# A change to a kernel

A Trainium2 kernel in raw Bass. Each change is traced through the code before it is run; then its result is given, and at the end why.

## The inputs

From the reference program:

~~~python
kernel_name = 'mk_seq_postln_d1_jaxref_r4_234f24'
~~~

The reference program's inputs, by name, type and shape:

~~~text
L0_attn_x: float32 [8, 512, 256]
L0_attn_Wq: float32 [256, 256]
L0_attn_Wk: float32 [256, 256]
L0_attn_Wv: float32 [256, 512]
L0_attn_Wg: float32 [256, 512]
L0_attn_Wo: float32 [512, 256]
L0_attn_gn_weight: float32 [128]
L0_ffn_w_gate: int32 [768, 256]
L0_ffn_w_up: int32 [768, 256]
L0_ffn_w_down: int32 [256, 768]
~~~

## The kernel

This version passes the check below. Parts that the changes do not touch are left out, as marked.

~~~python
from contextlib import ExitStack
import numpy as np
import concourse.bass as bass
from concourse import mybir
F32 = mybir.dt.float32
F32R = mybir.dt.float32r
I32 = mybir.dt.int32
ALU = mybir.AluOpType
ACT = mybir.ActivationFunctionType
P = 128
D = 256
KD = D // P
# ... lines 13 to 20 left out
TS = SEQ // P
# ... lines 22 to 24 left out
X1T_LAG, DOWN_LAG = 3, 6
WARM_UP = 8
FFN_LAG = 4
NATURAL = 2 * TS
FFN_PARTS = 6
PACKED = NATURAL + 1
# ... lines 31 to 52 left out
def build_block(nc, xT, x, w_proj, w_o, gn, w_ffn, rope, rope_by_row, out, k_rows, x1_rows):
    tokens = x.shape[0]
    NT = tokens // P
    NSEQ = NT // TS
    LAST = NT + DOWN_LAG + 2
    with ExitStack() as ctx:
# ... lines 59 to 165 left out
        qk_done, v_done, g_done = sem("qk_done"), sem("v_done"), sem("g_done")
        rot_parts, rotated = sem("rot_parts"), sem("rotated")
        k_parts, q_cosines = sem("k_parts"), sem("q_cosines")
# ... lines 169 to 173 left out
        v_copied, g_gated = sem("v_copied"), sem("g_gated")
        scores_done, masked = sem("scores_done"), sem("masked")
        o_done, state_done = sem("o_done"), sem("state_done")
        state_half, state_kept = sem("state_half"), sem("state_kept")
        update_done, mid_kept, next_kept, recalled = sem("update_done"), sem("mid_kept"), sem("next_kept"), sem("recalled")
        squared, ms_ready, rms_ready, y_ready = sem("squared"), sem("ms_ready"), sem("rms_ready"), sem("y_ready")
        yT_done, yT_high, yT_split = sem("yT_done"), sem("yT_high"), sem("yT_split")
        wo_done, z1_ready, z1_stats, z1_moments = sem("wo_done"), sem("z1_ready"), sem("z1_stats"), sem("z1_moments")
# ... lines 182 to 188 left out
        down_done, z2_ready, z2_stats, z2_moments = sem("down_done"), sem("z2_ready"), sem("z2_stats"), sem("z2_moments")
# ... lines 190 to 195 left out
        def at(n, lag):
            s = n + lag
            return s, s // TS, s % TS
# ... lines 199 to 261 left out
        def natural(s):
            return isinstance(s, int) and s < NATURAL
# ... lines 264 to 279 left out
        def g_bank(s, t):
            if s >= PACKED:
                return packed_rows(s, 4)
            return b_ffn[0] if is_slot(s, 0) else row_bank(t, 3)
        def wo_bank(s, t):
            n = s - 2
            if n + 3 >= NT:
                return b_rows[LAST_ROWS["out", n]]
            return packed_rows(n + 3, 2) if n + 3 > PACKED else row_bank(t, 4)
        def down_bank(s, t):
            n = s - DOWN_LAG
            if n + 7 >= NT:
                return b_rows[LAST_ROWS["down", n]]
            return packed_rows(n + 7, 0) if n + 7 >= PACKED else row_bank(t + 1, 1)
        def x1_bank(s, t):
            return b_head[0] if isinstance(s, int) and s >= NT else b_ffn[(3 * t) % 2]
        def back(q, t, lag):
# ... lines 297 to 305 stand in the diff
            (NT + 3, 0): 1, (NT + 3, 2): 0}
        block = ctx.enter_context(nc.Block())
        @block.sync
        def _(sp):
            def load_xT(pair, ring):
                sp.dma_start(xT_raw[:, ring], xT[bass.ds(pair * P, P), :].rearrange("p (k n) -> p k n", k=KD)).then_inc(xT_in[ring], 16)
            def load_x(pair, ring):
                rows = x[bass.ds(pair * 2 * P, 2 * P), :].rearrange("(a p) d -> p a d", p=P)
                sp.dma_start(x_sb[:, 2 * ring:2 * ring + 2, :], rows).then_inc(x_in[ring], 16)
            def load_w_proj(c):
                for k in range(KD):
                    sp.dma_start(wp_raw[:, c, k], w_proj[c, k]).then_inc(wp_in[KD * c + k], 16)
            load_xT(0, 0)
            load_w_proj(0)
            load_w_proj(1)
            load_w_proj(2)
            sp.dma_start(rope_sb[:, 0], rope[0]).then_inc(rope_in[0], 16)
# ... lines 323 to 339 left out
            def slot(s, q, t):
# ... lines 341 to 349 left out
                if t % 2 == 0 and exists(m) and (not isinstance(s, int) or m + 4 < NT):
                    qm, tm = back(q, t, 3)
                    sp.wait_ge(z1_ready, m + 1)
# ... lines 353 to 364 left out
            def move_k(n):
                sp.wait_ge(scores_done, n)
# ... lines 367 to 399 left out
        def _(pe):
# ... lines 401 to 409 left out
            row_stages = [(0, v_copied), (DOWN_LAG + 1, z2_ready), (0, rot_parts), (0, g_gated), (2, z1_ready)]
            first_row_stages = [row_stages[2], row_stages[1], row_stages[0], *row_stages[3:]]
            turn_stages = [(2, yT_split), (0, qkT_kept)]
            def split_product(dst, stat, mov, begun=False, more=False, last_waits=None):
                n = len(stat)
                for i in range(n):
# ... lines 416 to 418 left out
                    for j, (a, b) in enumerate(passes):
                        if last_waits and i == n - 1 and j == len(passes) - 1:
                            last_waits()
                        mm = pe.matmul(dst, a, b, start=(i == 0 and j == 0 and not begun),
                                       stop=(i == n - 1 and j == len(passes) - 1 and not more),
                                   skip_group_check=begun or more)
# ... lines 425 to 448 left out
            def project(s, q, t, c, done):
# ... lines 450 to 460 left out
                elif without_down(s):
                    if c == 0 and s > 1:
                        pe.wait_ge(g_gated, s)
                    if c == 1 and exists(s - 3):
                        pe.wait_ge(z1_ready, s - 2)
                    elif c == 1:
                        pe.wait_ge(rot_parts, s)
                    if c == 2:
                        pe.wait_ge(v_copied, s + 1)
                elif s >= PACKED and c == 1:
                    pe.wait_ge(rot_parts, s + 1)
                    if has_q(s, t):
                        pe.wait_ge(k_parts, s - NATURAL + 1)
                elif s == PACKED:
                    pe.wait_ge(z2_ready, s - 6)
                elif s > PACKED:
                    pe.wait_ge(z1_ready, s - 2)
# ... lines 478 to 492 left out
                elif is_slot(s, 1) and c == 1:
                    split_product(dst[:], stat[:1], mov[:1], more=True)
                    turn_qk(0, 0, 0)
                    mm = split_product(dst[:], stat[1:], mov[1:], begun=True)
# ... lines 497 to 506 left out
            def keys_and_queries(s, q, t, last_waits=None):
# ... lines 508 to 511 left out
                if s > PACKED:
                    pe.wait_ge(g_gated, s)
                elif s == PACKED:
                    pe.wait_ge(z1_ready, s - 2)
# ... lines 516 to 522 left out
                if has_q(s, t):
                    mm = query_block(dst, *q_block(t), None if is_slot(s, NATURAL) else last_waits)
                mm.then_inc(qk_done, 1)
                if is_slot(s, NATURAL):
                    pe.wait_ge(qkT_kept, s)
                    query_block(b_turn, 0, 0, last_waits).then_inc(q_first_done, 1)
            def free_heads(s, q, t):
# ... lines 530 to 544 left out
                if tn < TS - 1:
                    pe.wait_ge(v_copied, n + 1)
# ... lines 547 to 550 left out
            def recall_and_score(s, q, t):
# ... lines 552 to 556 left out
                if exists(n):
# ... lines 558 to 569 left out
                    mm.then_inc(scores_done, 1)
            def turn_x1(s, q, t):
                n, tn = s - X1T_LAG, back(q, t, X1T_LAG)[1]
# ... lines 573 to 588 left out
            def retain(s, q, t):
# ... lines 590 to 593 left out
                pe.wait_ge(v_copied, n + 1)
# ... lines 595 to 616 left out
            def turn_y(s, q, t):
                n = s - 2
                if exists(n):
                    pe.wait_ge(y_ready, n + 1)
                    if n + 3 > PACKED:
                        if n + 3 == PACKED + 1 or n + 3 >= NT:
                            pe.wait_ge(qkT_kept, turned_before(n + 3) + (1 if n + 3 >= NT else 0))
                        pe.wait_ge(yT_split, n)
                    else:
                        wait_bank(s, 0, turn_stages)
                    if is_slot(s, NATURAL):
                        pe.wait_ge(q_first_copied, 1)
                    for h in range(H):
                        dst = b_turn[:, h * P:(h + 1) * P]
                        if chunked(n) and h % 2:
                            dst = turned(dst)
                        mm = pe.transpose(dst, y[:, h * P:(h + 1) * P], ident[:])
                    mm.then_inc(yT_done, 1)
            def heads_ready(s):
# ... lines 636 to 641 left out
                pe.wait_ge(v_copied, n + 1)
# ... lines 643 to 653 left out
            def recall(m):
                for a in range(2):
                    if a == 0 and m % TS == 0:
                        continue
                    kept = states[:, m % 2] if a == 0 else state_mid
                    for h in range(H):
                        mm = pe.matmul(o_of(m, h)[out_rows(h, a)], queries(m, h, a), kept[half(h), h // 2],
                                       start=h < 2, stop=False, skip_group_check=True)
                return mm
            def retain_chunks(m):
                for h in range(H):
                    for a in range(2):
                        mm = pe.matmul(o_of(m, h)[out_rows(h, a)], attn[half(a), h, 0:CHUNK],
                                       v_sb[half(a), m % 2, h * DV:(h + 1) * DV],
                                       start=False, stop=True, skip_group_check=True)
                mm.then_inc(o_done, 1)
            def heads(s):
                n, m = s - 1, s - 2
                if m >= CHUNKED:
                    recall(m)
# ... lines 674 to 678 left out
                mm.then_inc(scores_done, 1)
# ... lines 680 to 686 left out
                mm.then_inc(update_done, 1)
                if m >= CHUNKED:
                    pe.wait_ge(scores_done, n + 1)
                    retain_chunks(m)
            def last_recalls():
                n = NT - 1
                def recall_beside_scores(a):
                    for c in range(H // 2):
                        for i in range(2):
                            h = 2 * c + a
                            pe.matmul(o_of(n, h)[half(i)], queries(n, h, i), states[half(h), n % 2, c],
                                      start=a == 0 and c == 0, stop=False, skip_group_check=True)
                            h = 2 * c + 1 - a
                            q = qT[half(h), n // 2 % 2, c, (n % 2) * P:(n % 2 + 1) * P]
                            mm = pe.matmul(scores_of(n, h)[half(i)], qkT[half(h), 2 + c, half(i)], q,
                                           start=a == 0 and c == 0, stop=True, skip_group_check=True)
# ... lines 703 to 712 stand in the diff
                pe.wait_ge(masked, n + 1)
                for h in range(H):
                    mm = pe.matmul(o_of(n, h), attn[:, h, :], v_sb[:, n % 2, h * DV:(h + 1) * DV],
                                   start=False, stop=True, skip_group_check=True)
                mm.then_inc(o_done, 1)
            def gate_up_block(s, q, t, j, wide, last_waits=None):
                if not ffn_slot(s):
                    return
                f, ring = s - FFN_LAG, ((t - FFN_LAG) // 2) % 2
                hb, dst = 3 * (t % 2) + j, b_ffn[ffn_at(s, j)]
                if j == 0 or s >= NT - 1:
                    behind = 2 if s < NT - 1 or t % 2 == 0 or s == NT - 1 and dst is x1_bank(s, t) else 3
                    behind = 3 if moved_x1(s - 3) else behind
                    pe.wait_ge(x1T_split, s - behind)
                if s < PACKED:
                    if j == 0 and t > 0:
                        pe.wait_ge(state_half, halves_to(s - 1, q, t - 1))
                elif j == 0 and s < NT and t > 0:
                    pe.wait_ge(next_kept, nexts_to(s - 1))
                bb, jb = ffn_before(s, j)
                if ffn_slot(bb):
                    pe.wait_ge(h_ready[jb], bb - FFN_LAG + 1)
                mov = [(x1T_hi[:, ring, k, :], x1T_lo[:, ring, k, :]) for k in range(KD)]
                for kind in range(2):
                    stat = [(gate_up(wf_hi, k, kind, hb), gate_up(wf_lo, k, kind, hb) if wide else None)
                            for k in range(KD)]
                    mm = split_product(dst[:, kind * 256:(kind + 1) * 256], stat, mov,
                                       last_waits=last_waits if kind == 1 else None)
                mm.then_inc(ffn_done[j], 1)
            def attention_out(s, q, t, free=None, last_waits=None):
                n = s - 2
                if exists(n):
                    pe.wait_ge(yT_split, n + 1)
                    if is_slot(s, 2):
                        pe.wait_ge(wo_split, 1)
                    if without_down(s):
                        pe.wait_ge(rot_parts, s + 1)
                    elif free:
                        pe.wait_ge(*free)
                    elif n + 3 > PACKED:
                        pe.wait_ge(z2_ready, n - 3)
                    else:
                        wait_bank(s, 4, first_row_stages if natural(s) else row_stages)
                    stat = [(yT_hi[:, h * P:(h + 1) * P], yT_lo[:, h * P:(h + 1) * P]) for h in range(H)]
                    mov = [(wo_hi[:, h, :], wo_lo[:, h, :]) for h in range(H)]
                    split_product(wo_bank(s, t)[:, 0:D], stat, mov, last_waits=last_waits).then_inc(wo_done, 1)
            def down(s, q, t, wide, parts=(0, 1, 2), free=None, begun=False, more=False):
                n = s - DOWN_LAG
                if not exists(n):
                    return
                ring, at = ((t - DOWN_LAG) // 2) % 2, (t % 2) * P
                if not begun:
                    if free:
                        pe.wait_ge(*free)
                    else:
                        wait_bank(s + 1, 1, row_stages)
                for i, j in enumerate(parts):
                    pe.wait_ge(h_split[j], s - FFN_LAG if t % 2 == 0 else s - FFN_LAG - 1)
                    stat = [(h_hi[:, ring, hb, at:at + P], h_lo[:, ring, hb, at:at + P]) for hb in (j, 3 + j)]
                    mov = [(down_w(wf_hi, hb), down_w(wf_lo, hb) if wide else None) for hb in (j, 3 + j)]
                    mm = split_product(down_bank(s, t)[:, 0:D], stat, mov, begun or i > 0, more or i < len(parts) - 1)
                if not more:
                    mm.then_inc(down_done, 1)
# ... lines 776 to 782 left out
            def first_projection(s, q, t):
                if natural(s):
                    project(s, q, t, 0, qk_done)
                else:
                    project(s, q, t, 1, v_done)
            def to_projections(s, q, t, wide):
                q1, t1 = q, t - 1
                gate_up_block(s - 1, q1, t1, 1, wide)
                down(s - 1, q1, t1, wide)
                if natural(s) and not is_slot(s, FFN_LAG + 1):
                    project(s, q, t, 1, v_done)
# ... lines 794 to 796 left out
                if gate_first(s, t):
                    gate_up_block(s - 1, q1, t1, 2, wide)
                    keys_and_queries(s, q, t, heads_free)
                else:
                    gate_up_block(s - 1, q1, t1, 2, wide, None if natural(s) else heads_free)
# ... lines 802 to 804 left out
                turn_y(s, q, t)
                project(s, q, t, 2, g_done)
            def to_outputs(s, q, t):
                if isinstance(s, int) and s <= FFN_LAG:
                    retain(s, q, t)
                    attention_out(s, q, t)
                else:
                    attention_out(s, q, t)
# ... lines 813 to 815 left out
            def slot(s, q, t, wide):
                if is_slot(s, FFN_LAG + 1):
                    gate_up_block(s - 1, q, t - 1, 0, wide)
                else:
                    first_projection(s, q, t)
                to_projections(s, q, t, wide)
                gate_up_block(s, q, t, 0, wide)
                to_outputs(s, q, t)
            def packed_slot(s, wide):
                q, t = s // TS, s % TS
                ready = lambda: heads_ready(s)
                down(*at(s - 7, DOWN_LAG), wide, free=(g_gated, s) if s == PACKED else (v_copied, s))
                if s > PACKED:
                    gate_up_block(*at(s, -1), 0, wide)
                gate_up_block(*at(s, -1), 1, wide)
                if s > PACKED:
                    turn_y(*at(s - 3, 2))
                keys_and_queries(s, q, t)
                gate_up_block(*at(s, -1), 2, wide, ready if s == PACKED else None)
                if s > PACKED:
                    attention_out(*at(s - 3, 2), last_waits=ready)
                heads(s)
                project(s, q, t, 1, v_done)
                project(s, q, t, 2, g_done)
                turn_x1(s, q, t)
# ... lines 841 to 861 stand in the diff
                turn_y(*at(NT - 1, 2))
                gate_up_block(*at(NT + 1, 0), 0, wide)
                gate_up_block(*at(NT, 0), 1, wide)
                attention_out(*at(NT - 1, 2), free=(z2_ready, NT - 5))
                gate_up_block(*at(NT, 0), 2, wide)
                down(*at(NT - 5, DOWN_LAG), wide, (2,), free=(z1_ready, NT - 1), more=True)
# ... lines 868 to 875 stand in the diff
                gate_up_block(*at(NT + 3, 0), 1, wide)
                down(*at(NT - 4, DOWN_LAG), wide, (1,), begun=True, more=True)
# ... lines 878 to 886 stand in the diff
                down(*at(NT - 2, DOWN_LAG), wide, (0,), begun=True, more=True)
                down(*at(NT - 2, DOWN_LAG), wide, (2,), begun=True)
                down(*at(NT - 1, DOWN_LAG), wide, (2,), free=(z2_ready, NT - 2), more=True)
                down(*at(NT - 1, DOWN_LAG), wide, (0,), begun=True, more=True)
                down(*at(NT - 1, DOWN_LAG), wide, (1,), begun=True)
            def rest(wide):
                for s in range(FFN_LAG + 1, PACKED):
                    slot(s, s // TS, s % TS, wide)
                for s in range(PACKED, NT):
                    packed_slot(s, wide)
                drain(wide)
            pe.wait_ge(ones_filled, 1)
            warm(WARM_UP)
            pe.wait_ge(consts, 1)
            for s in range(FFN_LAG + 1):
                first_projection(s, s // TS, s % TS)
                to_projections(s, s // TS, s % TS, False)
# ... lines 904 to 907 left out
            project(s, s // TS, s % TS, 1, v_done)
# ... lines 909 to 915 left out
        def _(act):
            def split_xT(s, q, t):
                ring, at = t // 2, (t % 2) * P
                act.wait_ge(xT_in[ring], 16 * (q + 1))
                if exists(s - 4):
                    act.wait_ge(g_done, s - 3)
                act.copy(xT_hi[:, ring, :, at:at + P], xT_raw[:, ring, :, at:at + P]).then_inc(xT_high, 1)
            def keep_qk(s, q, t):
                n = s - 1
                if exists(n) and not moved(n):
                    act.wait_ge(qkT_done, turned_before(n) + 1)
                    if exists(n - 1):
                        act.wait_ge(scores_done, n)
                    first = 0 if natural(n) else 2
                    act.copy(qkT[:, first:4], b_turn[:, first * P:512].rearrange("p (b n) -> p b n", n=P)).then_inc(
                        qkT_kept, 1)
            def turn_quarters(dst, src, a):
                low, high = slice(a * DK, a * DK + DK // 2), slice(a * DK + DK // 2, (a + 1) * DK)
                act.copy(dst[low], src[high, 0:256])
                return act.copy(dst[high], src[low, 0:256])
# ... lines 936 to 944 stand in the diff
            def copy_first_q():
                act.wait_ge(q_first_done, 1)
                act.copy(q_first[:], b_turn[:, 0:256]).then_inc(q_first_copied, 1)
            def turn_first_q():
                act.wait_ge(q_first_copied, 1)
                turn_quarters(q_first_turn, q_first, 0)
                turn_quarters(q_first_turn, q_first, 1).then_inc(q_first_turned, 1)
            def copy_v(s, q, t):
                if exists(s):
                    act.wait_ge(v_done, s + 1)
                    if exists(s - 2):
                        act.wait_ge(o_done, s - 1)
                        if s < PACKED:
                            act.wait_ge(state_done, states_to(*back(q, t, 2)))
                    act.copy(v_sb[:, t % 2], v_bank(s, t)[:]).then_inc(v_copied, 1)
            def split_x1T(s, q, t):
                n = s - X1T_LAG
                if exists(n):
                    ring, at = ((t - 3) // 2) % 2, ((t - 3) % 2) * P
                    if moved_x1(n):
                        act.wait_ge(x1_moved, x1_moves(n))
                    else:
                        act.wait_ge(x1T_done, x1_turns(n) + 1)
                    if exists(n - 4):
                        act.wait_ge(ffn_done[2], n - 2 if (t - 3) % 2 == 0 else n - 3)
                    src = x1T_raw if moved_x1(n) else x1_bank(s, t)[:, 0:KD * P].rearrange("p (k n) -> p k n", k=KD)
                    act.copy(x1T_hi[:, ring, :, at:at + P], src).then_inc(x1T_high, 1)
            def gate_v(s, q, t):
                if exists(s):
                    act.wait_ge(g_done, s + 1)
                    if exists(s - 4):
                        act.wait_ge(y_ready, s - 3)
                    if not chunked(s):
                        act.activation(g_sb[:, t], g_bank(s, t)[:], ACT.Silu).then_inc(g_gated, 1)
# ... lines 979 to 984 left out
                    last.then_inc(g_gated, 1)
            def split_y(s, q, t):
                n = s - 2
                if exists(n):
                    act.wait_ge(yT_done, n + 1)
                    if exists(n - 1):
                        act.wait_ge(wo_done, n)
                    act.copy(yT_hi[:], b_turn[:]).then_inc(yT_high, 1)
            def mean_squares(s, q, t):
                n, tn = s - 1, back(q, t, 1)[1]
                if exists(n):
                    act.wait_ge(o_done, n + 1)
                    if exists(n - 2):
                        act.wait_ge(ms_ready, n - 1)
                    for h in range(H):
                        if h > 0 or exists(n - 1):
                            act.wait_ge(squared, 4 * n + h)
                        act.activation(sq[:], o_of(n, h), ACT.Square, scale=float(DV) ** -0.5,
                                       accum_out=ms[:, tn % 2, h:h + 1]).then_inc(squared, 1)
            def gate(s, t, j):
                if not ffn_slot(s):
                    return
                u, f = ffn_at(s, j), s - FFN_LAG
                act.wait_ge(ffn_done[j], f + 1)
                bb, jb = ffn_before(s, j)
                if ffn_slot(bb):
                    act.wait_ge(h_ready[jb], bb - FFN_LAG + 1)
                act.activation(act_g[:, u], b_ffn[u][:, 0:256], ACT.Silu, scale=SCALE).then_inc(silu_done[j], 1)
# ... lines 1013 to 1039 left out
            def steady_slot(s, q, t):
                prev = (s - 1, *back(q, t, 1))
                mean_squares(*prev)
                keep_qk(s, q, t)
                copy_v(s, q, t)
                gate(s - 1, t - 1, 1)
# ... lines 1046 to 1048 left out
                gate(s - 1, t - 1, 2)
# ... lines 1050 to 1052 left out
                split_x1T(s, q, t)
                split_y(s, q, t)
# ... lines 1055 to 1057 left out
                gate(s, t, 0)
                turn_first_q()
            def packed_slot(s):
                q, t = s // TS, s % TS
                b, tb = s - 1, (s - 1) % TS
                if s == PACKED:
                    mean_squares(*at(s - 2, 1))
                else:
                    if not moved_x1(s - 4):
                        split_x1T(*at(s - 4, X1T_LAG))
                    gate_v(*at(s, -1))
                if exists(s + 3):
                    split_xT(*at(s, 3))
                keep_qk(s, q, t)
                if s > PACKED:
                    gate(b, tb, 0)
                gate(b, tb, 1)
                if s > PACKED:
# ... lines 1076 to 1084 stand in the diff
                if s > PACKED:
                    mean_squares(*at(s - 2, 1))
                copy_v(s, q, t)
            def early_slot(s, q, t):
                prev = (s - 1, *back(q, t, 1))
                if s == 0:
                    copy_v(s, q, t)
                    gate_v(s, q, t)
                    split_xT(s + 2, *back(q, t, -2))
                    act.wait_ge(consts, 1)
                    act.copy(causal_chunk[half(0)], causal[half(0), 0:CHUNK])
                    act.copy(causal_chunk[half(1)], causal[half(1), CHUNK:P]).then_inc(chunk_filled, 1)
                    return
                keep_qk(s, q, t)
                if s == 4:
                    sum_low_ffn(2)
                split_xT(s + 2, *back(q, t, -2))
# ... lines 1102 to 1106 left out
                split_x1T(s, q, t)
                split_y(s, q, t)
# ... lines 1109 to 1113 left out
                mean_squares(s, q, t)
# ... lines 1115 to 1120 left out
            def first_ffn_slot(s, q, t):
                keep_qk(s, q, t)
                copy_v(s, q, t)
                gate(s - 1, t - 1, 0)
                split_xT(s + 2, *back(q, t, -2))
                gate(s - 1, t - 1, 1)
                split_h(s - 1, t - 1, 0)
                gate(s - 1, t - 1, 2)
                split_h(s - 1, t - 1, 1)
                split_x1T(s, q, t)
                split_y(s, q, t)
                split_h(s - 1, t - 1, 2)
                gate_v(s, q, t)
                gate(s, t, 0)
            def slot(s, q, t, ahead):
# ... lines 1136 to 1139 left out
                if s <= FFN_LAG:
                    early_slot(s, q, t)
                    return
                if s == FFN_LAG + 1:
                    first_ffn_slot(s, q, t)
                    return
                mean_squares(*prev)
                keep_qk(s, q, t)
                gate(s - 1, t - 1, 1)
                split_h(s - 1, t - 1, 0)
                split_h(s - 1, t - 1, 1)
                split_xT(s + 2, *back(q, t, -2))
                copy_v(s, q, t)
                gate(s - 1, t - 1, 2)
                split_x1T(s, q, t)
                split_y(s, q, t)
                split_h(s - 1, t - 1, 2)
# ... lines 1157 to 1167 stand in the diff
                mean_squares(*at(NT - 2, 1))
                gate(NT - 1, 3, 0)
                split_h(NT - 1, 3, 0)
                mean_squares(*at(NT - 1, 1))
                split_x1T(*at(NT - 3, X1T_LAG))
                split_y(*at(NT - 2, 2))
                gate(NT, 0, 0)
                split_h(NT, 0, 0)
                split_y(*at(NT - 1, 2))
                gate(NT + 1, 1, 0)
                gate(NT, 0, 1)
                split_h(NT + 1, 1, 0)
                split_h(NT, 0, 1)
                gate(NT, 0, 2)
                split_x1T(*at(NT - 2, X1T_LAG))
                split_h(NT, 0, 2)
                gate(NT + 1, 1, 1)
                gate(NT + 1, 1, 2)
                split_x1T(*at(NT - 1, X1T_LAG))
                split_h(NT + 1, 1, 1)
                split_h(NT + 1, 1, 2)
                gate(NT + 2, 2, 1)
                gate(NT + 3, 3, 1)
                split_h(NT + 2, 2, 1)
                split_h(NT + 3, 3, 1)
                gate(NT + 2, 2, 2)
                gate(NT + 2, 2, 0)
                split_h(NT + 2, 2, 2)
                split_h(NT + 2, 2, 0)
                gate(NT + 3, 3, 0)
                gate(NT + 3, 3, 2)
# ... lines 1199 to 1213 left out
        def _(dve):
# ... lines 1215 to 1241 left out
            def rotate_cos(s, q, t):
                if exists(s):
                    dve.wait_ge(qk_done, s + 1)
# ... lines 1245 to 1268 left out
            def rotate_k(s, q, t):
                if exists(s):
                    dve.wait_ge(qk_done, s + 1)
                    dve.wait_ge(rotated, s)
                    if not is_slot(s, NATURAL):
# ... lines 1274 to 1280 left out
            def rotate_q(s, q, t):
                if exists(s) and has_q(s, t):
                    pair, block = q_block(t)
                    if is_slot(s, NATURAL) or is_slot(s, NATURAL + 1):
                        dve.wait_ge(rope_q_in[pair], 16)
                    dve.wait_ge(z2_stats, s - DOWN_LAG)
                    dve.tensor_tensor(rot_c[:, 0:256], qk_bank(s, t)[:, 0:256], rope_q[:, pair, block, 0],
                                      ALU.mult).then_inc(q_cosines, 1)
            def sum_k(s, q, t):
                if exists(s):
                    if has_q(s, t):
                        dve.wait_ge(k_parts, s - NATURAL + 1)
# ... lines 1293 to 1310 left out
            def finish_q(s, q, t):
                if not natural(s) and has_q(s, t):
# ... lines 1313 to 1316 left out
                    dve.wait_ge(q_parts, 1 if is_slot(s, NATURAL) else s - 6)
                    if not (isinstance(s, int) and s < NATURAL + 3):
                        dve.wait_ge(scores_done, s - 1 if t % 2 else s - 2)
# ... lines 1320 to 1328 left out
            def packed_rotate_q(s, q, t):
                if has_q(s, t):
                    pair, block = q_block(t)
                    dve.wait_ge(qk_done, s + 1)
                    if s == PACKED:
                        dve.wait_ge(rope_q_in[pair], 16)
                    dve.wait_ge(q_rotated, s - 7)
                    dve.tensor_tensor(rot_c[:, 0:256], qk_bank(s, t)[:, 0:256], rope_q[:, pair, block, 0],
                                      ALU.mult).then_inc(q_cosines, 1)
            def packed_rotate_k(s, q, t):
                dve.wait_ge(qk_done, s + 1)
# ... lines 1340 to 1352 left out
            def add_q(s, q, t):
                if has_q(s, t):
                    pair, block = q_block(t)
                    dve.wait_ge(q_parts, s - 6)
                    dve.wait_ge(scores_done, s if t % 2 else s - 1)
# ... lines 1358 to 1370 left out
            def norm_1(s, q, t):
                n, tn = s - X1T_LAG, back(q, t, X1T_LAG)[1]
                if exists(n):
# ... lines 1374 to 1376 left out
                    if exists(n - 8):
                        dve.wait_ge(z2_ready, n - 7)
# ... lines 1379 to 1398 left out
            def mask(s, q, t):
                n = s - 1
                if exists(n):
                    dve.wait_ge(scores_done, n + 1)
# ... lines 1403 to 1422 left out
            def split_x1T(s, q, t):
                n = s - X1T_LAG
                if exists(n):
                    ring, at = ((t - 3) // 2) % 2, ((t - 3) % 2) * P
                    dve.wait_ge(x1T_high, n + 1)
                    src = x1T_raw if moved_x1(n) else x1_bank(s, t)[:, 0:KD * P].rearrange("p (k n) -> p k n", k=KD)
                    dve.tensor_tensor(x1T_lo[:, ring, :, at:at + P], src,
                                      x1T_hi[:, ring, :, at:at + P].bitcast(F32), ALU.subtract).then_inc(x1T_split, 1)
            def split_y(s, q, t):
                n = s - 2
                if exists(n):
                    dve.wait_ge(yT_high, n + 1)
                    dve.tensor_tensor(yT_lo[:], b_turn[:], yT_hi[:].bitcast(F32), ALU.subtract).then_inc(yT_split, 1)
# ... lines 1436 to 1466 left out
            def gated_output(s, q, t):
                n, tn = s - 1, back(q, t, 1)[1]
                if exists(n):
                    dve.wait_ge(rms_ready, n + 1)
                    dve.wait_ge(g_gated, n + 1)
# ... lines 1472 to 1478 left out
            def residual_1(s, q, t):
                n, (qn, tn) = s - 2, back(q, t, 2)
                if exists(n):
# ... lines 1482 to 1485 left out
                    dve.tensor_tensor(z1[:], wo_bank(s, t)[:, 0:D], x_sb[:, tn, :], ALU.add).then_inc(z1_ready, 1)
                    dve.wait_ge(z1_ready, n + 1)
                    dve.bn_stats(st1[:], z1[:]).then_inc(z1_stats, 1)
            def moments_1(n, waited=False):
                if exists(n):
                    if not waited:
                        dve.wait_ge(z1_stats, n + 1)
                    dve.bn_aggr(mv1[:], st1[:]).then_inc(z1_moments, 1)
            def residual_2(s, q, t):
                n, tn = s - DOWN_LAG, back(q, t, DOWN_LAG)[1]
                if exists(n):
# ... lines 1497 to 1499 left out
                    dve.scalar_tensor_tensor(z2[:, tn % 2], down_bank(s, t)[:, 0:D], SCALE * SCALE, x1_of(n),
                                             ALU.mult, ALU.add).then_inc(z2_ready, 1)
            def stats_2(s, q, t):
                n, tn = s - DOWN_LAG, back(q, t, DOWN_LAG)[1]
                if exists(n):
                    dve.wait_ge(z2_ready, n + 1)
# ... lines 1506 to 1521 left out
            def steady_slot(s, q, t):
# ... lines 1523 to 1534 left out
                split_x1T(s, q, t)
                add_lower(s, q, t)
                split_y(s, q, t)
                sum_k(s, q, t)
                add_upper(s, q, t)
                finish_q(s, q, t)
                residual_1(s, q, t)
                hidden(s, t, 0)
                moments_1(s - 2, waited=True)
            def packed_slot(s):
                q, t = s // TS, s % TS
                b, tb = s - 1, (s - 1) % TS
                if s > PACKED and not moved_x1(s - 4):
                    split_x1T(*at(s - 4, X1T_LAG))
                norm_2(*at(s - 8, DOWN_LAG + 1))
                if s == PACKED:
                    finish_first_q()
                else:
                    gated_output(*at(s - 3, 1))
                residual_2(*at(s - 7, DOWN_LAG))
                if s > PACKED:
                    hidden(b, tb, 0)
# ... lines 1557 to 1564 stand in the diff
                if s > PACKED:
                    residual_1(*at(s - 3, 2))
                    moments_1(s - 3)
                add_first_half(s - 1)
                turned_sines(s, q, t)
                add_second_half(s - 1)
                if moved_x1(s - 4):
                    split_x1T(*at(s - 4, X1T_LAG))
                norm_1(*at(s - 3, X1T_LAG))
                if moved_x1(s - 3):
                    block_x1(s - 3)
                sum_k(s, q, t)
                if moved(s):
                    block_k(s)
                add_q(s, q, t)
                mask(*at(s - 1, 1))
            def early_slot(s, q, t):
# ... lines 1582 to 1595 left out
                split_x1T(s, q, t)
# ... lines 1597 to 1602 left out
                split_y(s, q, t)
# ... lines 1604 to 1612 left out
                moments_1(s - 2)
            def first_ffn_slot(s, q, t):
# ... lines 1615 to 1624 left out
                split_x1T(s, q, t)
                add_lower(s, q, t)
                split_y(s, q, t)
# ... lines 1628 to 1631 left out
                moments_1(s - 2, waited=True)
            def slot(s, q, t):
# ... lines 1634 to 1646 left out
                rotate_sin(s, q, t)
                gated_output(*prev)
                hidden(s - 1, t - 1, 1)
                residual_2(*prev)
                stats_2(*prev)
                rotate(s, q, t)
                moments_2(s - DOWN_LAG - 1, back(q, t, DOWN_LAG + 1)[1], waited=True)
                hidden(s - 1, t - 1, 2)
                mask(s, q, t)
                split_x1T(s, q, t)
                add_lower(s, q, t)
                split_y(s, q, t)
                add_upper(s, q, t)
                residual_1(s, q, t)
                hidden(s, t, 0)
                moments_1(s - 2, waited=True)
            def drain():
# ... lines 1664 to 1671 stand in the diff
                hidden(NT - 1, 3, 0)
                moments_1(NT - 3)
                gated_output(*at(NT - 2, 1))
                norm_1(*at(NT - 3, X1T_LAG))
                residual_2(*at(NT - 7, DOWN_LAG))
                stats_2(*at(NT - 7, DOWN_LAG))
                moments_2(NT - 7, 1)
                split_x1T(*at(NT - 3, X1T_LAG))
                residual_2(*at(NT - 6, DOWN_LAG))
                split_y(*at(NT - 2, 2))
                gated_output(*at(NT - 1, 1))
                hidden(NT, 0, 0)
                stats_2(*at(NT - 6, DOWN_LAG))
                residual_1(*at(NT - 2, 2))
                moments_2(NT - 6, 2)
                split_y(*at(NT - 1, 2))
                moments_1(NT - 2)
                hidden(NT + 1, 1, 0)
                norm_2(*at(NT - 7, DOWN_LAG + 1))
                hidden(NT, 0, 1)
                norm_1(*at(NT - 2, X1T_LAG))
                norm_2(*at(NT - 6, DOWN_LAG + 1))
                residual_1(*at(NT - 1, 2))
                moments_1(NT - 1)
                hidden(NT, 0, 2)
                split_x1T(*at(NT - 2, X1T_LAG))
                norm_1(*at(NT - 1, X1T_LAG))
                hidden(NT + 1, 1, 1)
                hidden(NT + 1, 1, 2)
                split_x1T(*at(NT - 1, X1T_LAG))
# ... lines 1702 to 1732 left out
        def _(pool):
# ... lines 1734 to 1759 left out
            def rms_norm(s, q, t):
                n, tn = s - 1, back(q, t, 1)[1]
                if exists(n):
                    pool.wait_ge(squared, 4 * n + 4)
                    if exists(n - 2):
                        pool.wait_ge(y_ready, n - 1)
                    pool.tensor_tensor(ms_eps[:, tn % 2], ms[:, tn % 2], eps[:], ALU.add).then_inc(ms_ready, 1)
                    pool.wait_ge(ms_ready, n + 1)
                    pool.tensor_tensor(rms[:, tn % 2], ms_eps[:, tn % 2], half_neg[:], ALU.pow).then_inc(rms_ready, 1)
# ... lines 1769 to 1785 left out
            def steady_slot(s, q, t):
                prev = (s - 1, *back(q, t, 1))
                inv_std_1(*prev)
                rms_norm(*prev)
# ... lines 1790 to 1795 left out
            def packed_slot(s):
                b, tb = s - 1, (s - 1) % TS
                if s == PACKED:
                    inv_std_1(*at(s - 3, 2))
                    rms_norm(*at(s - 2, 1))
                elif exists(s + 2):
                    split_xT(*at(s, 2))
                split_h(b, tb, 0)
                split_h(b, tb, 1)
# ... lines 1805 to 1807 left out
                split_h(b, tb, 2)
                if s > PACKED:
                    rms_norm(*at(s - 2, 1))
            def slot(s, q, t, ahead):
                if not natural(s):
                    steady_slot(s, q, t)
                    return
                before = (s - 1, *back(q, t, 1))
                if s <= FFN_LAG + 1:
                    rms_norm(*before)
                    inv_std_1(*before)
                else:
                    inv_std_1(*before)
                    rms_norm(*before)
                split_h(s - 1, t - 1, 0)
                split_h(s - 1, t - 1, 1)
                if ahead:
                    split_xT(s + 2, *back(q, t, -2))
                if is_slot(s, 0):
                    scale_wo()
                inv_std_2(s, q, t)
                split_h(s - 1, t - 1, 2)
            def drain():
                split_h(NT - 1, 3, 1)
                split_h(NT - 1, 3, 2)
                rms_norm(*at(NT - 2, 1))
                inv_std_1(*at(NT - 3, 2))
                split_h(NT - 1, 3, 0)
                rms_norm(*at(NT - 1, 1))
                inv_std_2(*at(NT - 7, DOWN_LAG + 1))
                split_h(NT, 0, 0)
                inv_std_2(*at(NT - 6, DOWN_LAG + 1))
                inv_std_1(*at(NT - 2, 2))
                split_h(NT + 1, 1, 0)
                split_h(NT, 0, 1)
                inv_std_1(*at(NT - 1, 2))
                split_h(NT, 0, 2)
                split_h(NT + 1, 1, 1)
                split_h(NT + 1, 1, 2)
                inv_std_2(*at(NT - 5, DOWN_LAG + 1))
                split_h(NT + 2, 2, 1)
                split_h(NT + 3, 3, 1)
                inv_std_2(*at(NT - 4, DOWN_LAG + 1))
                split_h(NT + 2, 2, 2)
                split_h(NT + 2, 2, 0)
                split_h(NT + 3, 3, 0)
# ... lines 1854 to 1895 left out
~~~

## The check

Each version is built for the chip and then run in the instruction-level simulator with its race detector on. The run must end, and the outputs must be finite and agree with the reference within bounds. A version can fail by a data race, a semaphore race, a deadlock, NaN or inf, wrong values, a read of memory that it has not written, or a refusal by the build. The simulator fills memory that was never written with NaN and refuses most reads of bytes that still belong to an earlier tile.

## Change 1, to the kernel above

~~~diff
--- before.py
+++ after.py
@@ -297,9 +297,8 @@
             d = t - lag
             return q + d // TS, d % TS
         LAST_ROWS = {
-            ("down", NT - 7): 1, ("out", NT - 3): 0, ("down", NT - 6): 0, ("out", NT - 2): 1, ("out", NT - 1):
-            0, ("down", NT - 5): 1, ("down", NT - 4): 0, ("down", NT - 3): 1, ("down", NT - 2): 0, ("down", NT
-            - 1): 1}
+            ("down", NT - 7): 0, ("out", NT - 3): 1, ("down", NT - 6): 1, ("out", NT - 2): 0, ("out", NT - 1): 1,
+            ("down", NT - 5): 0, ("down", NT - 4): 1, ("down", NT - 3): 0, ("down", NT - 2): 1, ("down", NT - 1): 0}
         LAST_FFN_BANKS = {
             (NT - 1, 1): 0, (NT - 1, 2): 1, (NT - 1, 0): 0, (NT, 0): 1, (NT + 1, 0): 0, (NT, 1): 1, (NT, 2):
             0, (NT + 1, 1): 1, (NT + 1, 2): 0, (NT + 2, 1): 1, (NT + 3, 1): 0, (NT + 2, 2): 1, (NT + 2, 0): 0,
@@ -703,10 +702,10 @@
                     return mm
                 pe.wait_ge(next_kept, nexts_to(n - 1))
                 recall_beside_scores(0).then_inc(recalled, 1)
-                recall(n - 1)
+                recall(n - 1).then_inc(recalled, 1)
                 pe.wait_ge(recalled, 1)
                 recall_beside_scores(1).then_inc(scores_done, 1)
-                pe.wait_ge(scores_done, n + 1)
+                pe.wait_ge(recalled, 2)
                 retain_chunks(n - 1)
             def last_retain():
                 n = NT - 1
@@ -841,21 +840,21 @@
                 if not moved(s):
                     turn_qk(s, q, t)
             def drain(wide):
-                down(*at(NT - 7, DOWN_LAG), wide, (0,), free=(g_gated, NT), more=True)
+                down(*at(NT - 7, DOWN_LAG), wide, (0,), free=(v_copied, NT), more=True)
                 down(*at(NT - 7, DOWN_LAG), wide, (2,), begun=True, more=True)
+                turn_y(*at(NT - 3, 2))
                 gate_up_block(*at(NT - 1, 0), 1, wide)
-                turn_y(*at(NT - 3, 2))
                 gate_up_block(*at(NT - 1, 0), 2, wide)
                 heads_ready(NT)
                 last_recalls()
-                attention_out(*at(NT - 3, 2), free=(v_copied, NT))
+                attention_out(*at(NT - 3, 2), free=(g_gated, NT))
                 gate_up_block(*at(NT - 1, 0), 0, wide)
                 down(*at(NT - 6, DOWN_LAG), wide, (2,), free=(z1_ready, NT - 2), more=True)
                 down(*at(NT - 6, DOWN_LAG), wide, (1,), begun=True, more=True)
                 last_retain()
                 down(*at(NT - 7, DOWN_LAG), wide, (1,), begun=True)
+                turn_y(*at(NT - 2, 2))
                 turn_x1(*at(NT - 3, X1T_LAG))
-                turn_y(*at(NT - 2, 2))
                 down(*at(NT - 6, DOWN_LAG), wide, (0,), begun=True)
                 gate_up_block(*at(NT, 0), 0, wide)
                 attention_out(*at(NT - 2, 2), free=(z2_ready, NT - 6))
@@ -868,8 +867,8 @@
                 turn_x1(*at(NT - 2, X1T_LAG))
                 gate_up_block(*at(NT + 1, 0), 1, wide)
                 gate_up_block(*at(NT + 1, 0), 2, wide)
+                down(*at(NT - 5, DOWN_LAG), wide, (0,), begun=True, more=True)
                 turn_x1(*at(NT - 1, X1T_LAG))
-                down(*at(NT - 5, DOWN_LAG), wide, (0,), begun=True, more=True)
                 down(*at(NT - 5, DOWN_LAG), wide, (1,), begun=True)
                 down(*at(NT - 4, DOWN_LAG), wide, (0,), free=(z1_ready, NT), more=True)
                 gate_up_block(*at(NT + 2, 0), 1, wide)
@@ -878,9 +877,9 @@
                 down(*at(NT - 4, DOWN_LAG), wide, (2,), begun=True)
                 gate_up_block(*at(NT + 2, 0), 2, wide)
                 gate_up_block(*at(NT + 2, 0), 0, wide)
-                down(*at(NT - 3, DOWN_LAG), wide, (1,), free=(z2_ready, NT - 4), more=True)
                 gate_up_block(*at(NT + 3, 0), 0, wide)
                 gate_up_block(*at(NT + 3, 0), 2, wide)
+                down(*at(NT - 3, DOWN_LAG), wide, (1,), free=(z2_ready, NT - 4), more=True)
                 down(*at(NT - 3, DOWN_LAG), wide, (2,), begun=True, more=True)
                 down(*at(NT - 2, DOWN_LAG), wide, (1,), free=(z2_ready, NT - 3), more=True)
                 down(*at(NT - 3, DOWN_LAG), wide, (0,), begun=True)
@@ -936,9 +935,11 @@
             def turn_q(s, q, t, a):
                 if exists(s) and has_q(s, t):
                     if a == 0:
-                        act.wait_ge(q_cosines, s - NATURAL + 1)
+                        act.wait_ge(qk_done, s + 1)
                         if not is_slot(s, NATURAL):
                             act.wait_ge(q_parts, s - 7)
+                    else:
+                        act.wait_ge(q_cosines, s - NATURAL + 1)
                     last = turn_quarters(q_turn, qk_bank(s, t), a)
                     if a == 1:
                         last.then_inc(rot_parts, 1)
@@ -1076,9 +1077,12 @@
                     split_y(*at(s - 3, 2))
                 split_h(b, tb, 0)
                 split_h(b, tb, 1)
-                gate(b, tb, 2)
+                if s > PACKED:
+                    gate(b, tb, 2)
                 turn_q(s, q, t, 0)
                 turn_q(s, q, t, 1)
+                if s == PACKED:
+                    gate(b, tb, 2)
                 split_h(b, tb, 2)
                 if moved_x1(s - 4):
                     split_x1T(*at(s - 4, X1T_LAG))
@@ -1157,11 +1161,11 @@
                 gate_v(s, q, t)
                 gate(s, t, 0)
             def drain():
+                split_x1T(*at(NT - 4, X1T_LAG))
+                keep_qk(*at(NT - 1, 1))
                 gate_v(*at(NT - 1, 0))
-                keep_qk(*at(NT - 1, 1))
-                split_x1T(*at(NT - 4, X1T_LAG))
+                split_y(*at(NT - 3, 2))
                 gate(NT - 1, 3, 1)
-                split_y(*at(NT - 3, 2))
                 split_h(NT - 1, 3, 1)
                 gate(NT - 1, 3, 2)
                 split_h(NT - 1, 3, 2)
@@ -1557,8 +1561,11 @@
                 hidden(b, tb, 1)
                 if s > PACKED:
                     split_y(*at(s - 3, 2))
+                if s == PACKED:
+                    packed_rotate_q(s, q, t)
                 packed_rotate_k(s, q, t)
-                packed_rotate_q(s, q, t)
+                if s > PACKED:
+                    packed_rotate_q(s, q, t)
                 stats_2(*at(s - 7, DOWN_LAG))
                 hidden(b, tb, 2)
                 moments_2(s - 7, (s - 7) % TS)
@@ -1664,8 +1671,8 @@
                 norm_2(*at(NT - 8, DOWN_LAG + 1))
                 gated_output(*at(NT - 3, 1))
                 split_x1T(*at(NT - 4, X1T_LAG))
+                split_y(*at(NT - 3, 2))
                 hidden(NT - 1, 3, 1)
-                split_y(*at(NT - 3, 2))
                 hidden(NT - 1, 3, 2)
                 residual_1(*at(NT - 3, 2))
                 mask(*at(NT - 1, 1))
~~~

### Trace

1. Hunks in order.
- `LAST_ROWS`: the two row banks swap for all ten drain outputs.
- `last_recalls`: `recall(n - 1)` also increments `recalled`; the wait before `retain_chunks` becomes `recalled` 2 instead of `scores_done` n+1.
- PE `drain`: free waits of `down(NT-7)` and `attention_out(NT-3)` swap (`v_copied`, `g_gated`). `turn_y(NT-3)` and `turn_y(NT-2)` move up, `down(NT-5,(0,))` moves before `turn_x1(NT-1)`, and `down(NT-3,(1,))` moves behind two gate blocks.
- ACT `turn_q`: half 0 waits `qk_done`; only half 1 waits `q_cosines`.
- ACT `packed_slot`: at `PACKED`, `gate(b, tb, 2)` goes behind `turn_q`.
- ACT `drain`: `split_x1T(NT-4)`, `keep_qk`, `gate_v`, `split_y(NT-3)`, then the gate.
- DVE `packed_slot`: q cosines before k at `PACKED`.
- DVE `drain`: `split_y(NT-3)` before `hidden(NT-1,3,1)`.

2. Row banks: does each tenant wait for the one before it? The old `down(NT-7)` used bank 1 with `g_gated, NT`, and the old out(NT-3) used bank 0 with `v_copied, NT`. So g(NT-1) sits in bank 1 and v(NT-1) in bank 0. New: down(NT-7) takes bank 0 behind `v_copied, NT`, and out(NT-3) takes bank 1 behind `g_gated, NT`. Both match.

3. Chain of bank 1:
- out(NT-3), then down(NT-6) behind `z1_ready, NT-2`, which is z1 of NT-3.
- out(NT-1) behind `z2_ready, NT-5`, which is z2 of NT-6.
- down(NT-4) behind `z1_ready, NT`, then down(NT-2) behind `z2_ready, NT-3`, z2 of NT-4.

Chain of bank 0:
- down(NT-7), then out(NT-2) behind `z2_ready, NT-6`.
- down(NT-5) behind `z1_ready, NT-1`, then down(NT-3) behind `z2_ready, NT-4`.
- down(NT-1) behind `z2_ready, NT-2`.

Each wait names the reader of the preceding tenant. No accumulation group is opened in a bank that still holds an open one: down(NT-7) closes with part 1 before out(NT-2), and down(NT-6) closes in bank 1 before out(NT-1).

4. `recalled`: can wait 1 be met by different increments? Both increments come from PE matmuls. The Trainium skill (TensorE page) says matmuls start and complete in program order, so 1 is always `recall_beside_scores(0)` and 2 is always `recall(n - 1)`. The semaphore holds.

5. What did the removed `scores_done` wait protect? `retain_chunks(n-1)` accumulates onto `o_of(n-1)`, whose earlier writer is `recall(n-1)`; `recalled` 2 covers it. `recall_beside_scores(1)` may now still run, writing `o_of(n, h)` and `scores_of(n, h)`. Could these share a bank with `o_of(n-1)`? `o_of` and `scores_of` are left out. ACT's `mean_squares(NT-2)` reads `o_of(NT-2)` after its `o_done`, while `last_retain` waits only `masked` before writing `o_of(NT-1)`, as printed. That would conflict already if they shared a bank, unless `masked` covers those reads. The attn operand for n-1 was guarded before by `heads_ready(NT)`, unchanged, and `attn` for n is not written until `scores_done` reaches n+1. No fault is shown.

6. Start of drain, looking for a cycle. PE: down(NT-7) needs `v_copied` NT, from the last line of ACT `packed_slot(NT-1)`. Then `turn_y(NT-3)` needs `y_ready` NT-2, `qkT_kept`, and `yT_split` NT-3. DVE `gated_output(NT-3)` is second in its drain, and needs `rms_ready` NT-2 (pool `packed_slot(NT-1)`) and `g_gated` NT-2 (earlier). ACT first does `split_x1T(NT-4)`: its turn is the end of PE `packed_slot(NT-1)` or a move begun by DVE in that slot. Its ring wait is `ffn_done[2]` >= NT-6, while PE has already issued the block giving NT-5. Then `keep_qk(NT-1)` needs `scores_done` NT-1, issued in `heads(NT-1)`. `gate_v(NT-1)` needs `g_done` NT. None needs anything behind `turn_y` on PE.

7. ACT `split_y(NT-3)` now precedes `gate(NT-1,3,1)`; PE issues `turn_y(NT-3)` before that gate block, so it agrees. DVE has `split_y` before `hidden(NT-1,3,1)`: it waits `yT_high`, already reached on ACT. `attention_out(NT-3)` waits `g_gated` NT and `yT_split` NT-2, both produced without it. No cycle.

8. `turn_y(NT-2)` before `turn_x1(NT-3)`: it needs `y_ready` NT-1. DVE does `gated_output(NT-2)` before `norm_1(NT-3)`. That needs mean squares of NT-2, reached from `retain_chunks`. ACT does `split_x1T(NT-3)` before `split_y(NT-2)`, but PE waits for neither between the two turns; `b_turn` is guarded by `yT_split` >= NT-2. Open.

9. `down(NT-5,(0,))`: s = NT+1, t = 1, so it waits `h_split[0]` >= NT-4, the pair ending in slot NT-1. `split_h(NT-1,3,0)` is long past. The group is already begun in bank 0. The moved `down(NT-3,(1,))` only comes later; its final part was already behind both gate blocks, so residual NT-3 gains no new dependency. Its operands are ring 0 of h, while slots NT+2 and NT+3 fill the other ring.

10. `turn_q` half 0: are source and destination ready? The source is written by PE before `qk_done` s+1. The destination `q_turn` was read by DVE one slot before, guarded by `q_parts, s - 7`. Data order is complete.

11. Bank rule on the same lines: DVE `packed_rotate_q` reads `qk_bank(s, t)[:, 0:256]` on all partitions after the same `qk_done`, and ACT half 0 reads rows 0 to 63 of that bank. At slot 10, ACT's waits before it include `h_ready` of earlier blocks and `ffn_done[2]`, and none is behind `packed_rotate_q`. So two reads of one bank and quadrant can overlap. The Trainium skill (PSUM page) says ACT and DVE reads there collide on the chip. Both accesses are reads, so no bytes can differ by order; whether the detector counts read against read is not shown. At `PACKED` half 1 can likewise overlap `packed_rotate_k`. This remains the real risk.

12. Does PE overwrite the qk bank too early? `project(..., 1, ...)` waits `rot_parts` s+1, incremented by half 1 after `q_cosines`, and also `k_parts`. ACT half 0 precedes half 1 on the in-order queue. All readers are covered, including with q before k at `PACKED`.

13. DVE q before k at s = 9: `q_rotated` >= 2 must come from earlier DVE work (`finish_first_q` precedes); its increments are left out. `rope_q_in[pair]` is a load. ACT `gate(b,tb,2)` behind `turn_q`: `q_cosines` comes before `hidden(b, tb, 2)` on DVE, and PE issues the keys before that gate block. No cycle.

14. Weighing: bank swap, waits and reorderings agree. The riskiest access is ACT half 0 reading the qk bank beside DVE's read; data order is closed by `act.wait_ge(qk_done, s + 1)`, and reuse by `rot_parts` and `k_parts`. Only a read-against-read bank check would fail it. The forecast is a pass, with a bank conflict as the alternative.

Verdict before the run: it passes the check (chance of passing: 70 in 100).

### Result

The version failed with a data race.

~~~text
PsumBankConflict: PSUM bank conflict (core 0): Activation READ(b_rows0) and the earlier DVE READ(b_rows0) both use PSUM bank 0, partitions 32-63, and nothing orders them: the earlier instruction is DVE instruction #167 and engine Activation is only synchronized with DVE instructions through #160.
Prior Instruction I-11939 : DVE TensorTensor wait:S[z2_stats]>=2 out=[dt.float32@rot_c_set:[[512, 128], [1, 256]]] in=[dt.float32@b_rows0_set:[[512, 128], [1, 256]], dt.float32@rope_q_set+512:[[2048, 128], [1, 256]]] op=AluOpType.mult  update:S[q_cosines]++1
Current Instruction I-10252 : ACT TensorCopy wait:S[qk_done]>=9 out=[dt.float32@q_turn_set:[[256, 32], [1, 256]]] in=[dt.float32@b_rows0_set+16384:[[512, 32], [1, 256]]] 
~~~

## Trying a fix

Step 11 found this bank overlap, naming slot 10. Here the DVE `TensorTensor`, #167, is `rotate_q` at slot 8, and ACT's `qk_done>=9` is half 0 there, synchronized only through #160. Both halves need `q_cosines`; at `PACKED`, k must also precede q, as step 11's last overlap shows.

~~~diff
--- before.py
+++ after.py
@@ -936,9 +936,7 @@
                 if exists(s) and has_q(s, t):
                     if a == 0:
-                        act.wait_ge(qk_done, s + 1)
+                        act.wait_ge(q_cosines, s - NATURAL + 1)
                         if not is_slot(s, NATURAL):
                             act.wait_ge(q_parts, s - 7)
-                    else:
-                        act.wait_ge(q_cosines, s - NATURAL + 1)
                     last = turn_quarters(q_turn, qk_bank(s, t), a)
                     if a == 1:
@@ -1562,9 +1560,6 @@
                 if s > PACKED:
                     split_y(*at(s - 3, 2))
-                if s == PACKED:
-                    packed_rotate_q(s, q, t)
                 packed_rotate_k(s, q, t)
-                if s > PACKED:
-                    packed_rotate_q(s, q, t)
+                packed_rotate_q(s, q, t)
                 stats_2(*at(s - 7, DOWN_LAG))
                 hidden(b, tb, 2)
~~~

Waiting for `q_cosines` before half 0 orders both ACT reads after the DVE q read. With k before q at `PACKED`, the same count covers the k reads too. Both orders come from the passing version, and DVE issues `packed_rotate_q` without needing this slot's ACT turn, so no cycle appears. The remaining risk is a second fault in the drain's new bank and wait order, or in `gate` behind `turn_q`, hidden by the early stop. Chance of passing: 75 in 100.

The patched version failed with a data race.

~~~text
PsumBankConflict: PSUM bank conflict (core 0): PE WRITE(b_head0) and the earlier PE WRITE(b_head0) both use PSUM bank 3, partitions 64-95, and nothing orders them: the earlier instruction is PE instruction #3483 and engine PE is only synchronized with PE instructions through #3475. PSUM collision: two Tensor Engine matmuls from different row tiles (stationary operands at SBUF partitions 0 and 64, tiling mode 64x64) write the same PSUM bank quadrant (partitions 64-127 and 64-127) without ordering. The PE array runs different row tiles of one tiling mode concurrently; on trn2 this is NRT error 1004 (PSUM_COLLISION) at 4 or more fp32 columns per matmul and silently wrong sums at 1-2 columns. Order the two with a semaphore wait, or put them on different banks. (neuron-cc's scheduler fences such pairs, in a pass concourse does not run; Tile serializes the accesses to each PSUM bank.)
[cut]
~~~

### A second try, on top of the first

The first fault is gone; another now shows. Both writes are PE's, into `b_head0`; the message is cut before its instruction lines. It names row tiles 0 and 64 and partitions 64-127. `last_recalls` issues eight matmuls in `recall_beside_scores(1)` after `recall(n - 1)`, likely #3475 to #3483. Its last has c=1, i=1: h=2, row tile 0, scores into `half(1)`. `retain_chunks(n - 1)` with a=1 uses row tile 64, and likely reaches the same bank. The change's wait `recalled` 2 counts only through `recall(n - 1)`, so step 5's bank argument fails. The repair must wait for the eight matmuls: `scores_done` n+1, as `heads` does. The second `recalled` increment then serves nothing and goes.

~~~diff
--- before.py
+++ after.py
@@ -703,8 +703,8 @@
                 pe.wait_ge(next_kept, nexts_to(n - 1))
                 recall_beside_scores(0).then_inc(recalled, 1)
-                recall(n - 1).then_inc(recalled, 1)
+                recall(n - 1)
                 pe.wait_ge(recalled, 1)
                 recall_beside_scores(1).then_inc(scores_done, 1)
-                pe.wait_ge(recalled, 2)
+                pe.wait_ge(scores_done, n + 1)
                 retain_chunks(n - 1)
             def last_retain():
~~~

`scores_done` n+1 is incremented by the last of the eight matmuls, and PE completes matmuls in order, so every recall and score write precedes `retain_chunks(n - 1)`. The wait adds no cycle, since its producer stands directly before it. `last_recalls` matches the passing version again. What remains is the rest of the drain, not yet run: swapped row banks, earlier turns and the moved down parts, whose waits agreed in steps 2, 3 and 9. Chance of passing: 80 in 100.

The patched version passed the check.

The run confirms both waits: ACT's half 0 behind `q_cosines`, `retain_chunks` behind `scores_done`. It was not run on a chip. The patch cures both faults but gives up half 0's early read, q before k at `PACKED`, and that retain's overlap. "k must also precede q" is too strong: that hunk was not tested alone. "#3475 to #3483" is nine numbers; the eight are likely #3476 to #3483. The message shows two PE writes in `b_head0`, but it is cut before it names the two matmuls, and `o_of`, `scores_of` and `out_rows` are left out: which pair met was inferred, and the passing run agrees with it. The second try also counts the earlier turns among the waits that agreed in steps 2, 3 and 9; those steps do not treat the turns, and step 8 left one of them open.

## Why change 1 failed

Two rules decide the case. The message and the Trainium skill's PSUM page forbid two engines from using one bank and quadrant together, reads against reads included. `qk_done` comes from PE and orders both readers after the matmuls, not against each other; before the change, `q_cosines` ordered them.

The second rule is for TensorE alone: writes from different row tiles of one tiling mode to one bank and quadrant need a wait or an explicit drain between them, because queue order does not keep them apart. The old wait for `scores_done` n+1 ordered them.

A chip would be harmed if the reads overlap: that page measures ScalarE-read with VectorE-read raising `PSUM_COLLISION` and returning mostly wrong data. No chip run is shown for this kernel (not run).

The trace in hindsight. Step 11 reached the first conflict, then set it aside: "whether the detector counts read against read is not shown". The PSUM page counts read pairs, so step 14 should have forecast a failure by a data race. Step 11 also started at slot 10; `is_slot(s, NATURAL)` points to slot 8 as the first to try, where step 10's `q_parts, s - 7` guard is skipped.

Step 5 asked whether the matmuls of `recall_beside_scores(1)` share a bank with `o_of(n-1)`, but answered with an ACT read and `last_retain`, a different pair. It never compared the row tiles of two PE writes, and the second run failed there. So its "No fault is shown" settled nothing, and step 14's "bank swap, waits and reorderings agree" is false for the wait before `retain_chunks(n - 1)`. It also closed `attn` on `scores_done` reaching n+1, but `recall_beside_scores(1)` raises it before `retain_chunks(n - 1)` is issued, so that gives no protection; the body of `mask` is left out. Step 8 ended "Open" and was never closed.

Step 11's second suspicion, half 1 beside `packed_rotate_k` at `PACKED`, is likely real but was not run. The patched version restores k before q, so `q_cosines` again follows the k instruction.

To carry over. When a wait on another reader's semaphore is replaced by one on the writer's, check whether both readers use the same PSUM bank and 32-partition quadrant. On trn2 a ScalarE read and a VectorE read there must be ordered even though neither writes. When a wait between TensorE matmuls is moved earlier, check also that those it no longer covers do not write the same bank and quadrant from another row tile.
